# Starting the output projection inside the attention tail: the first two attention tiles are split on the Pool engine and the first projection tile is issued before the last head products

A Trainium2 kernel in raw Bass, reviewed for correctness before it was run.

## The reference

~~~python
import numpy as np
import jax
import jax.numpy as jnp
def _softmax(x, axis=-1):
    return jax.nn.softmax(x, axis=axis)
def _gelu(x):
    return jax.nn.gelu(x, approximate=True)
def _silu(x):
    return jax.nn.silu(x)
def _sigmoid(x):
    return jax.nn.sigmoid(x)
def _layernorm(x, axis=-1, eps=1e-05):
    m = jnp.mean(x, axis=axis, keepdims=True)
    v = jnp.var(x, axis=axis, keepdims=True)
    return (x - m) / jnp.sqrt(v + eps)
def _scatter_add(tgt, idx, src, axis=0):
    return tgt.at[idx].add(src)
def _segment_sum(src, seg, n):
    return jax.ops.segment_sum(src, seg, n)
kernel_name = 'mk_lm_tower_d1_tok_ids2048_r4_fe0bb3'
def setup_inputs(seed: int=0):
    np.random.seed(seed)
    _w = jnp.asarray
    def _rec_inputs():
        import jax
        import jax.numpy as jnp
        _rk = jax.random.key(seed)
        x = jax.random.randint(jax.random.fold_in(_rk, 1), (2, 1024), 0, 127998, jnp.int32)
        return x
    x = _rec_inputs()
    def _L0_tok_setup():
        import jax, jax.numpy as jnp
        import numpy as np
        VOCAB = 32000
        D_MODEL = 512
        LATENT = 128
        NUM_HOT = 8000
        def _maps(hot_token_ids, vocab):
            hot_mask = jnp.zeros((vocab,), dtype=bool).at[hot_token_ids].set(True)
            tok2hot = jnp.full((vocab,), 0, dtype=jnp.int32).at[hot_token_ids].set(jnp.arange(hot_token_ids.shape[0], dtype=jnp.int32))
            tok2cold = jnp.cumsum((~hot_mask).astype(jnp.int32)) - 1
            tok2cold = jnp.clip(tok2cold, 0, None)
            return (hot_mask, tok2hot, tok2cold)
        key = jax.random.key(seed)
        k1, k2, k3, k4 = jax.random.split(key, 4)
        input_ids = jax.random.randint(k1, (4, 1024), 0, VOCAB, dtype=jnp.int64 if jax.config.jax_enable_x64 else jnp.int32)
        hot_token_ids = jnp.arange(NUM_HOT, dtype=jnp.int32)
        hot_emb_w = jax.random.normal(k2, (NUM_HOT, D_MODEL), dtype=jnp.float32)
        cold_emb_w = jax.random.normal(k3, (VOCAB - NUM_HOT, LATENT), dtype=jnp.float32)
        proj_w = jax.random.normal(k4, (D_MODEL, LATENT), dtype=jnp.float32) / np.sqrt(LATENT)
        return {'input_ids': input_ids, 'hot_token_ids': hot_token_ids, 'hot_emb_w': hot_emb_w, 'cold_emb_w': cold_emb_w, 'proj_w': proj_w}
    _L0_tok_all = _L0_tok_setup()
    _L0_tok_in = {k: v for k, v in _L0_tok_all.items() if k in ('hot_token_ids', 'hot_emb_w', 'cold_emb_w', 'proj_w')}
    del _L0_tok_all
    def _L0_attn_setup():
        import jax, jax.numpy as jnp
        import numpy as np
        import math
        D_MODEL = 512
        NUM_HEAD = 16
        HEAD_DIM = D_MODEL // NUM_HEAD
        def _trunc_normal(key, shape, std):
            return jax.random.truncated_normal(key, -3.0, 3.0, shape, dtype=jnp.float32) * std
        key = jax.random.key(seed)
        kx, kp, ko = jax.random.split(key, 3)
        b, s = (4, 512)
        x = jax.random.normal(kx, (b, s, D_MODEL), dtype=jnp.float32)
        sigma_p = math.sqrt(2.0 / (D_MODEL + 3 * D_MODEL))
        w_project = _trunc_normal(kp, (3 * D_MODEL, D_MODEL), sigma_p)
        sigma_o = math.sqrt(2.0 / (D_MODEL + D_MODEL))
        w_out = _trunc_normal(ko, (D_MODEL, D_MODEL), sigma_o)
        return {'x': x, 'w_project': w_project, 'w_out': w_out}
    _L0_attn_all = _L0_attn_setup()
    _L0_attn_in = {k: v for k, v in _L0_attn_all.items() if k in ('w_project', 'w_out')}
    del _L0_attn_all
    def _L0_ffn_setup():
        import jax, jax.numpy as jnp
        import numpy as np
        TOPK = 2
        NORM_TOPK = True
        SCALE = 1.0
        EPS = 1e-09
        key = jax.random.key(seed)
        ks = jax.random.split(key, 9)
        h, i, E = (512, 256, 16)
        std = 0.02
        return {'x': jax.random.normal(ks[0], (1, 512, h), jnp.float32), 'Wr': jax.random.normal(ks[1], (E, h), jnp.float32) * std, 'bias': jnp.zeros((E,), jnp.float32), 'Wg': jax.random.normal(ks[2], (E, h, i), jnp.float32) * std, 'Wu': jax.random.normal(ks[3], (E, h, i), jnp.float32) * std, 'Wd': jax.random.normal(ks[4], (E, i, h), jnp.float32) * std, 'sWg': jax.random.normal(ks[5], (h, i), jnp.float32) * std, 'sWu': jax.random.normal(ks[6], (h, i), jnp.float32) * std, 'sWd': jax.random.normal(ks[7], (i, h), jnp.float32) * std}
    _L0_ffn_all = _L0_ffn_setup()
    _L0_ffn_in = {k: v for k, v in _L0_ffn_all.items() if k in ('Wr', 'bias', 'Wg', 'Wu', 'Wd', 'sWg', 'sWu', 'sWd')}
    del _L0_ffn_all
    return {'x': x, 'L0_tok_hot_token_ids': _L0_tok_in['hot_token_ids'], 'L0_tok_hot_emb_w': _L0_tok_in['hot_emb_w'], 'L0_tok_cold_emb_w': _L0_tok_in['cold_emb_w'], 'L0_tok_proj_w': _L0_tok_in['proj_w'], 'L0_attn_w_project': _L0_attn_in['w_project'], 'L0_attn_w_out': _L0_attn_in['w_out'], 'L0_ffn_Wr': _L0_ffn_in['Wr'], 'L0_ffn_bias': _L0_ffn_in['bias'], 'L0_ffn_Wg': _L0_ffn_in['Wg'], 'L0_ffn_Wu': _L0_ffn_in['Wu'], 'L0_ffn_Wd': _L0_ffn_in['Wd'], 'L0_ffn_sWg': _L0_ffn_in['sWg'], 'L0_ffn_sWu': _L0_ffn_in['sWu'], 'L0_ffn_sWd': _L0_ffn_in['sWd']}
def reference(x, L0_tok_hot_token_ids, L0_tok_hot_emb_w, L0_tok_cold_emb_w, L0_tok_proj_w, L0_attn_w_project, L0_attn_w_out, L0_ffn_Wr, L0_ffn_bias, L0_ffn_Wg, L0_ffn_Wu, L0_ffn_Wd, L0_ffn_sWg, L0_ffn_sWu, L0_ffn_sWd):
    import jax
    import jax.numpy as jnp
    def _L0_tok_ref(input_ids, hot_token_ids, hot_emb_w, cold_emb_w, proj_w):
        import jax, jax.numpy as jnp
        import numpy as np
        VOCAB = 32000
        D_MODEL = 512
        LATENT = 128
        NUM_HOT = 8000
        def _maps(hot_token_ids, vocab):
            hot_mask = jnp.zeros((vocab,), dtype=bool).at[hot_token_ids].set(True)
            tok2hot = jnp.full((vocab,), 0, dtype=jnp.int32).at[hot_token_ids].set(jnp.arange(hot_token_ids.shape[0], dtype=jnp.int32))
            tok2cold = jnp.cumsum((~hot_mask).astype(jnp.int32)) - 1
            tok2cold = jnp.clip(tok2cold, 0, None)
            return (hot_mask, tok2hot, tok2cold)
        hot_mask, tok2hot, tok2cold = _maps(hot_token_ids, VOCAB)
        flat = input_ids.reshape(-1)
        is_hot = hot_mask[flat]
        hot_vec = hot_emb_w[tok2hot[flat]]
        cold_lat = cold_emb_w[tok2cold[flat]]
        cold_vec = cold_lat @ proj_w.T
        out = jnp.where(is_hot[:, None], hot_vec, cold_vec)
        return out.reshape(*input_ids.shape, D_MODEL)
    def _L0_attn_ref(x, w_project, w_out):
        import jax, jax.numpy as jnp
        import numpy as np
        import math
        D_MODEL = 512
        NUM_HEAD = 16
        HEAD_DIM = D_MODEL // NUM_HEAD
        def _trunc_normal(key, shape, std):
            return jax.random.truncated_normal(key, -3.0, 3.0, shape, dtype=jnp.float32) * std
        b, s, d = x.shape
        qkv = jnp.einsum('bsd,od->bso', x, w_project)
        qkv = qkv.reshape(b, s, 3, NUM_HEAD, HEAD_DIM)
        qkv = jnp.transpose(qkv, (2, 0, 3, 1, 4))
        q, k, v = (qkv[0], qkv[1], qkv[2])
        att = jnp.einsum('bhqd,bhkd->bhqk', q, k) / math.sqrt(HEAD_DIM)
        causal = jnp.triu(jnp.ones((s, s), dtype=bool), k=1)
        att = jnp.where(causal[None, None, :, :], jnp.float32(-1000000000.0), att)
        att = jax.nn.softmax(att, axis=-1)
        out = jnp.einsum('bhqk,bhkd->bhqd', att, v)
        out = jnp.transpose(out, (0, 2, 1, 3)).reshape(b, s, d)
        return jnp.einsum('bsd,od->bso', out, w_out)
    def _L0_ffn_ref(x, Wr, bias, Wg, Wu, Wd, sWg, sWu, sWd):
        import jax, jax.numpy as jnp
        import numpy as np
        TOPK = 2
        NORM_TOPK = True
        SCALE = 1.0
        EPS = 1e-09
        b, s, h = x.shape
        E = Wr.shape[0]
        xt = x.reshape(b * s, h)
        logits = xt @ Wr.T + bias
        probs = jax.nn.softmax(logits, axis=-1)
        topk_val, topk_idx = jax.lax.top_k(probs, TOPK)
        if NORM_TOPK:
            w = topk_val / (jnp.sum(topk_val, axis=-1, keepdims=True) + EPS)
        else:
            w = topk_val
        w = w * SCALE
        g = jnp.einsum('th,ehi->tei', xt, Wg)
        u = jnp.einsum('th,ehi->tei', xt, Wu)
        y = jnp.einsum('tei,eih->teh', jax.nn.silu(g) * u, Wd)
        oh = jax.nn.one_hot(topk_idx, E, dtype=x.dtype)
        routed = jnp.einsum('tke,tk,teh->th', oh, w, y)
        shared = jax.nn.silu(xt @ sWg) * (xt @ sWu) @ sWd
        return (routed + shared).reshape(b, s, h)
    h = _L0_tok_ref(x, L0_tok_hot_token_ids, L0_tok_hot_emb_w, L0_tok_cold_emb_w, L0_tok_proj_w)
    h = h + _L0_attn_ref(_layernorm(h, axis=-1), L0_attn_w_project, L0_attn_w_out)
    h = h + _L0_ffn_ref(_layernorm(h, axis=-1), L0_ffn_Wr, L0_ffn_bias, L0_ffn_Wg, L0_ffn_Wu, L0_ffn_Wd, L0_ffn_sWg, L0_ffn_sWu, L0_ffn_sWd)
    return h
_drawn_inputs = setup_inputs
def setup_inputs(seed=0):
    import zlib
    import numpy as np
    out = dict(_drawn_inputs(seed))
    spreads = {'L0_ffn_bias': (0.0, 2.0)}
    factors = {'L0_ffn_Wr': 10.629}
    for name, (base, spread) in spreads.items():
        noise = np.random.default_rng([zlib.crc32(name.encode()), seed]).standard_normal(out[name].shape)
        drawn = base * np.exp(spread * noise) if base else spread * noise
        out[name] = jnp.asarray(drawn.astype(out[name].dtype))
    for name, factor in factors.items():
        out[name] = (out[name] * factor).astype(out[name].dtype)
    return out
~~~

## The kernel before

This version passed the check below.

Parts that the change does not touch are left out, as marked.

~~~python
from contextlib import ExitStack
import concourse.bass as bass
from concourse import mybir
F32 = mybir.dt.float32
F32R = mybir.dt.float32r
BF16 = mybir.dt.bfloat16
I32 = mybir.dt.int32
U32 = mybir.dt.uint32
ALU = mybir.AluOpType
ACT = mybir.ActivationFunctionType
AX = mybir.AxisListType
P = 128
VOCAB, NUM_HOT, NUM_COLD = 32000, 8000, 24000
BATCH, SEQ, D = 2, 1024, 512
T = BATCH * SEQ
NT = T // P
KC = D // P
LATENT = 128
HEADS, HD = 16, 32
GROUPS, GH = HEADS // 4, 4
ATT_SCALE = float(HD) ** -0.5
QT = SEQ // P
LN_EPS = 1e-5
E, TOPK, FF = 16, 2, 256
W_EPS = 1e-9
HI = VOCAB // 256
HOT_P, HOT_C = 125, 64
SKIP = 100000.0
TILES = TOPK * T // P + E - 1
WRING = 6
EARLY_EXPERTS = 4
LAG = 2
EARLY_LOOKS = 11
FIRST_FILL = {7: 0, 8: 1, 9: 4, 11: 2, 12: 3, 13: 5}
SPLIT0 = 5
SLOT_RING = 6
SLOT0 = 6
PSLOTS = 2
ROUTED_RING = 8
X_RING = 16
GATHER_AHEAD = 14
ZERO_PARTS = 4
# ... lines 43 to 49 left out
def build(nc, a, out):
    ctx = ExitStack()
    with ctx:
        def sb(name, shape, dt=F32, where=ctx):
            return where.enter_context(nc.sbuf_tensor(name, shape, dt))
        def sem(name):
            return ctx.enter_context(nc.semaphore(name))
# ... lines 57 to 69 left out
        psum = ctx.enter_context(nc.psum_tensor("psum", [P, 8, 512], F32))
        def bank(i, n=1):
            return psum[:, i:i + n, :].rearrange("p a n -> p (a n)")
        xn2_dram = nc.dram_tensor("xn2_scratch", [T, D], F32, kind="Internal").ap()
        h_dram = nc.dram_tensor("h_scratch", [T, D], F32, kind="Internal").ap()
# ... lines 75 to 335 left out
        BATCHES = 4
        PER = NT // BATCHES
        HEAD = 16
        STACKED = 16 * 8 * GH
        STEPS = QT * GH
        FILLS = 6
        NARROW = STEPS // 2
# ... lines 343 to 349 left out
        UB = len(banks)
        UCOPY = {e: sum(copier(*x) == e for x in banks) for e in ("act", "dve")}
# ... lines 352 to 379 left out
        def att_sp(sp):
            for u in range(1, 2 * GROUPS):
                if u % 2 and u < 2 * GROUPS - 1:
                    sp.wait_ge(s_wqlo, KC * (u // 2 + 1))
                    load_wq(sp, u // 2 + 1)
                sp.wait_ge(s_S, HEAD + (u - 1) * STEPS + NARROW)
                for side in range(2):
                    stack_half(sp, u, side, 0)
                if u % 2 and u < 2 * GROUPS - 1:
                    sp.wait_ge(s_fill, HEAD + FILLS * (u + 1))
                    load_wv(sp, u // 2 + 1)
# ... lines 391 to 397 left out
        def split_part(pool, u, side, half):
# ... lines 399 to 404 left out
            pool.tensor_tensor(part_lo[:, side, c], full[:, side, :],
                               part_hi[:, side, c].bitcast(F32), ALU.subtract).then_inc(s_lo, 1)
        def split_rows_in(pool, u, half, c, part="both"):
            if u == 1 and half == 0:
                pool.wait_ge(s_xC, 12)
            elif u == 1 and c == 0:
                pool.wait_ge(s_xC, NT)
                pool.wait_ge(s_xpused, 1)
# ... lines 413 to 426 left out
            pool.wait_ge(s_xphi, n)
            pool.tensor_tensor(x_lo[:, c, :], src, x_hi[:, c, :].bitcast(F32), ALU.subtract).then_inc(s_xplo, 1)
        def split_weights_in(pool, u, c):
            g = u // 2
# ... lines 431 to 437 left out
            pool.wait_ge(s_wqhi, 4 * g + c + 1)
            pool.tensor_tensor(wq_lo[:, c, :], src, wq_hi[:, c, :].bitcast(F32), ALU.subtract).then_inc(s_wqlo, 1)
        def att_pool(pool):
            for u in range(1, 2 * GROUPS):
                for c in range(KC):
                    if u % 2 == 0:
# ... lines 444 to 452 left out
        def fill_evac(eng, who, u, f, b):
            src = bank(7)
            n = HEAD + FILLS * u + f + 1
            if f in (0, 2) and who == "act":
                eng.wait_ge(s_fill, n)
                eng.wait_ge(s_lo, HEAD + 4 * u + (1 if f else -1))
                eng.activation(full[:, 0, :], src, ACT.Copy, scale=-ATT_SCALE).then_inc(s_fact, 1)
            if f in (1, 3) and who == "dve":
                eng.wait_ge(s_fill, n)
                eng.wait_ge(s_lo, HEAD + 4 * u + (2 if f == 3 else 0))
                eng.tensor_copy(full[:, 1, :], src).then_inc(s_fdve, 1)
            if f in (4, 5) and who == ("act", "dve")[f - 4]:
                eng.wait_ge(s_fill, n)
                eng.wait_ge(s_PV, HEAD + (u - 1) * QT)
                dst = v_unit[b][:, 4 * (f - 4):4 * (f - 4) + 4, :].rearrange("p a n -> p (a n)")
                if who == "act":
# ... lines 469 to 483 left out
        def first_low(dve, c):
# ... lines 485 to 488 left out
            if side < 2:
                dve.wait_ge(s_hi, HEAD + 2 * half + side + 1)
                if side == 0:
                    dve.scalar_tensor_tensor(out=part_lo[:, 0, cols], in0=bank(7), scalar=-ATT_SCALE,
                                             in1=part_hi[:, 0, cols].bitcast(F32), op0=ALU.mult,
                                             op1=ALU.subtract).then_inc(s_lo, 1)
                else:
                    dve.tensor_tensor(part_lo[:, 1, cols], bank(7), part_hi[:, 1, cols].bitcast(F32),
                                      ALU.subtract).then_inc(s_lo, 1)
            elif half == 1:
                dve.wait_ge(s_fill, HEAD + n + 1)
# ... lines 500 to 519 left out
        def fill_piece(pe, u, b, f, k, loads):
# ... lines 521 to 524 left out
                pe.wait_ge(copied, HEAD + 3 * u + count)
            if f < 4:
                side, half = f % 2, f // 2
                if side == 0:
                    pe.wait_ge(s_wqlo, 4 * (u // 2) + k + 1)
                    pe.wait_ge(s_xplo, 8 * (u - 1) + 4 * half + k + 1)
                for t, (w, x) in enumerate(((wq_hi, x_lo), (wq_hi, x_hi), (wq_lo, x_hi))):
                    mm = pe.matmul(bank(7), w[:, k, side * P:(side + 1) * P], x[:, k, :],
                                   start=(k == 0 and t == 0), stop=(k == KC - 1 and t == 2), skip_group_check=True)
                if side == 1 and k < KC - 1:
                    mm.then_inc(s_xpused, 1)
            else:
                mm = value_products(pe, b, f, k)
            if k == KC - 1:
                mm.then_inc(s_fill, 1)
        def value_products(pe, b, f, k):
            t0 = b * SEQ + ((f - 4) * 4 + k) * P
            for c in range(KC):
                mm = pe.matmul(bank(7)[:, k * P:(k + 1) * P], xnT[:, c, t0:t0 + P],
                               w_unit[:, c, 2 * P:3 * P], start=(c == 0), stop=(c == KC - 1))
            return mm
        def att_pe(pe):
            def scores(u, b, n):
                i, h = n // GH, n % GH
                if n < 2:
                    pe.wait_ge(s_E, HEAD + u * STEPS - 1)
                elif n < 4:
                    pe.wait_ge(s_E, HEAD + u * STEPS)
                elif n < NARROW:
                    pe.wait_ge(s_E, HEAD + u * STEPS + n - 3)
                elif n == NARROW:
                    pe.wait_ge(s_E, HEAD + u * STEPS + n - 2)
                else:
                    pe.wait_ge(s_E, HEAD + u * STEPS + n - 1)
                dst = score_bank(n)
                if n == NARROW:
                    pe.wait_ge(s_high[b], STACKED * (u // 2 + 1))
                qs = q_stack[:, h, i * P:(i + 1) * P]
                for c0, ks in ((0, k_low[b]), (512, k_high))[0:1 if n < NARROW else 2]:
                    c1 = min(max((i + 1) * P, c0 + 256), c0 + 512)
                    mm = pe.matmul(dst[:, c0:c1], qs, ks[:, h, 0:c1 - c0], start=True, stop=True)
                mm.then_inc(s_S, 1)
            def turn(u, n):
# ... lines 568 to 576 left out
            def heads(u, b, i):
                last = bank_no(i, GH - 1, turned_banks(i) - 1) + 1
                for e, s in (("act", s_Ca), ("dve", s_Cd)):
                    pe.wait_ge(s, HEAD + u * UCOPY[e] + copies(e, last))
                pe.wait_ge(s_AT, HEAD + u * QT + i)
                for j in range(i + 1):
                    for h in range(GH):
                        pe.matmul(bank(6)[32 * h:32 * h + 32, 0:P], v_unit[b][:, j, 32 * h:32 * h + 32],
                                  probsT[i % 2][:, h, j * P:(j + 1) * P], start=(j == 0), stop=(j == i))
                pe.wait_ge(s_Z, HEAD + u * QT + i + 1)
                pe.transpose(bank(6)[:, P:2 * P], z_inv[:, i % 2, :, :].rearrange("p h d -> p (h d)"),
                             ident[:, :]).then_inc(s_PV, 1)
            def unit(u, b, g, prev, nxt):
                for n in range(STEPS):
                    if n + 2 < NARROW:
                        scores(u, b, n + 2)
                    elif NARROW <= n + 1 < STEPS:
                        scores(u, b, n + 1)
                    elif n + 1 == STEPS and nxt:
                        first_scores(u + 1, 1 - b, g + b)
                    if n >= 1:
                        turn(u, n - 1)
                    elif prev:
                        turn(u - 1, STEPS - 1)
                    if nxt and 0 <= (n - 2) // 5 < FILLS and (n - 2) % 5 < KC:
                        fill_piece(pe, u + 1, 1 - b, (n - 2) // 5, (n - 2) % 5, 16 * (g + 1 + b))
                    if n % GH == 2:
                        if n > GH:
                            heads(u, b, n // GH - 1)
                        elif prev:
                            heads(u - 1, 1 - b, QT - 1)
            def first_scores(u, b, g):
                pe.wait_ge(s_low[b], STACKED * (g + 1))
                pe.wait_ge(s_fact, HEAD + 3 * u + 3)
                pe.wait_ge(s_fdve, HEAD + 3 * u + 3)
                scores(u, b, 0)
                scores(u, b, 1)
            first_scores(0, 0, 0)
            unit(0, 0, 0, False, True)
            for g in range(GROUPS - 1):
                unit(2 * g + 1, 1, g, True, True)
                unit(2 * g + 2, 0, g + 1, True, True)
            last = 2 * GROUPS - 1
            unit(last, 1, GROUPS - 1, True, False)
            turn(last, STEPS - 1)
            heads(last, 1, QT - 1)
        def copy_turned(eng, who, u, n):
            i, h = n // GH, n % GH
            for k in range(turned_banks(i)):
                if copier(i, h, k) != who:
                    continue
                m = bank_no(i, h, k)
                eng.wait_ge(s_T, HEAD + u * UB + m + 1)
                eng.wait_ge(s_PV, HEAD + u * QT + i - 1)
                c0, c1 = 4 * k * P, min(4 * k + 4, i + 1) * P
                dst, src = probsT[i % 2][:, h, c0:c1], bank(4 + m % 2)[:, 0:c1 - c0]
                if who == "act":
                    eng.copy(dst, src).then_inc(s_Ca, 1)
                else:
                    eng.tensor_copy(dst, src).then_inc(s_Cd, 1)
        def att_act(act):
            def exp(u, n):
                i, h = n // GH, n % GH
                act.wait_ge(s_M, HEAD + u * STEPS + n + 1)
                if n >= 2:
                    j, k = (n - 2) // GH, (n - 2) % GH
                    act.wait_ge(s_T, HEAD + u * UB + bank_no(j, k, turned_banks(j) - 1) + 1)
                else:
                    act.wait_ge(s_T, HEAD + u * UB - (2 if n == 0 else 0))
                act.wait_ge(s_Z, HEAD + u * QT + i - 1)
                act.activation(probs[n % PSLOTS][:, 0:(i + 1) * P], score_bank(n)[:, 0:(i + 1) * P], ACT.Exp,
                               bias=nmax[:, n % 4:n % 4 + 1], scale=-1.0,
                               accum_out=z_sum[:, i % 2, h:h + 1]).then_inc(s_E, 1)
            def z_row(u, i):
                act.wait_ge(s_PV, HEAD + u * QT + i + 1)
                act.wait_ge(s_AT, HEAD + u * QT + i - 1)
                act.copy(z_rows[:, i % 2, :], bank(6)[:, P:2 * P]).then_inc(s_ZR, 1)
            def unit(u, b, prev, nxt):
                for n in range(STEPS):
# ... lines 656 to 659 left out
                    exp(u, n)
                    if nxt and (n - 2) % 5 == 4 % 5 and 0 <= (n - 2) // 5 - 0 < FILLS:
                        fill_evac(act, "act", u + 1, (n - 2) // 5 - 0, 1 - b)
                    if n % GH == 3:
                        if n > GH:
                            z_row(u, n // GH - 1)
                        elif prev:
                            z_row(u - 1, QT - 1)
            unit(0, 0, False, True)
            for g in range(GROUPS - 1):
                unit(2 * g + 1, 1, True, True)
                unit(2 * g + 2, 0, True, True)
            last = 2 * GROUPS - 1
            unit(last, 1, True, False)
            for n in (STEPS - 2, STEPS - 1):
                copy_turned(act, "act", last, n)
            z_row(last, QT - 1)
        def att_dve(dve):
            def row_max(u, n):
# ... lines 679 to 681 left out
                row = score_bank(n)[:, 0:(i + 1) * P]
                dve.tensor_tensor_reduce(out=row, in0=row, in1=mask_row[:, (QT - 1 - i) * P:QT * P], scale=1.0,
                                         scalar=3.0e38, op0=ALU.add, op1=ALU.min,
                                         accum_out=nmax[:, n % 4:n % 4 + 1]).then_inc(s_M, 1)
            def z_invert(u, i):
                dve.wait_ge(s_E, HEAD + u * STEPS + GH * i + GH)
                dve.wait_ge(s_PV, HEAD + u * QT + i - 1)
                dve.reciprocal(z_rec[:, i % 2, :], z_sum[:, i % 2, :]).then_inc(s_Zr, 1)
                dve.wait_ge(s_Zr, HEAD + u * QT + i + 1)
                dve.tensor_copy(z_inv[:, i % 2, :, :],
                                z_rec[:, i % 2, :].unsqueeze(2).to_broadcast([P, GH, HD])).then_inc(s_Z, 1)
            def normalize(u, b, i, g):
                dve.wait_ge(s_ZR, HEAD + u * QT + i + 1)
                dst = attnT[:, g * T + b * SEQ + i * P:g * T + b * SEQ + (i + 1) * P]
                dve.tensor_tensor(dst, bank(6)[:, 0:P], z_rows[:, i % 2, :], ALU.mult).then_inc(s_AT, 1)
            def unit(u, b, g, pg, nxt):
                for n in range(STEPS):
                    row_max(u, n)
                    if nxt and (n - 2) % 5 == 4 % 5 and 0 <= (n - 2) // 5 - 0 < FILLS:
                        fill_evac(dve, "dve", u + 1, (n - 2) // 5 - 0, 1 - b)
                    if n >= 2:
# ... lines 703 to 705 left out
                    if n % GH == 0:
                        if n:
                            z_invert(u, n // GH - 1)
                        elif pg is not None:
                            z_invert(u - 1, QT - 1)
                    if n % GH == 3:
                        if n > GH:
                            normalize(u, b, n // GH - 1, g)
                        elif pg is not None:
                            normalize(u - 1, 1 - b, QT - 1, pg)
            unit(0, 0, 0, None, True)
            for g in range(GROUPS - 1):
                unit(2 * g + 1, 1, g, g, True)
                unit(2 * g + 2, 0, g + 1, g, True)
            last = 2 * GROUPS - 1
            unit(last, 1, GROUPS - 1, GROUPS - 1, False)
            for n in (STEPS - 2, STEPS - 1):
                copy_turned(dve, "dve", last, n)
            z_invert(last, QT - 1)
            normalize(last, 1, QT - 1, GROUPS - 1)
        def inv_std(pool, c):
            pool.wait_ge(s_var, c + 1)
# ... lines 728 to 731 left out
        ATT_DONE = HEAD + 2 * GROUPS * QT
        LAST = TILES - 1
        SHARED = NT
        PLANNED = 5
        EXPERTS_PLANNED = 2
        SLOTS_TO = [0, 3, 8, 13, 18, 23, 28, 32]
        def attn_tile(c):
            return attnT[:, :].rearrange("p (g t) -> p g t", g=GROUPS)[:, :, c * P:(c + 1) * P]
        def moe_sp(sp):
            units = 2 * GROUPS
            sp.wait_ge(s_hst, 16 * NT)
            sp.wait_ge(s_fill, HEAD + FILLS * units)
            sp.wait_ge(s_low[1], STACKED * GROUPS)
            sp.wait_ge(s_high[1], STACKED * GROUPS)
            sp.wait_ge(s_fact, HEAD + FILLS // 2 * units)
            sp.wait_ge(s_fdve, HEAD + FILLS // 2 * units)
            sp.wait_ge(s_S, HEAD + STEPS * (units - 1))
            sp.wait_ge(s_PV, HEAD + QT * (units - 1))
            sp.dma_start(wo[:, :, :], a["woT"]).then_inc(s_wo, 16)
            for c in range(NT):
                if c == NT - KC:
                    sp.wait_ge(s_wolo, KC)
                sp.dma_start(acc[:, c, :], h_dram[c * P:(c + 1) * P, :]).then_inc(s_hl[c // 4], 16)
            sp.dma_start(wr[:, :, :], a["wrT"]).then_inc(s_rtw, 16)
            sp.dma_start(bias[:, :], a["bias"]).then_inc(s_rtw, 16)
            sp.wait_ge(s_AT, ATT_DONE)
            sp.dma_start(ws_full[:, 0:KC, :], a["sgu"]).then_inc(s_sw, 16)
            sp.dma_start(ws_full[:, KC:KC + 2, :], a["sd"]).then_inc(s_sw, 16)
# ... lines 760 to 769 left out
            def store(c):
                sp.wait_ge(s_acc, c + 1)
                sp.dma_start(out[c * P:(c + 1) * P, :], acc[:, c, :]).then_inc(s_out, 16)
            sp.wait_ge(s_op, NT)
            sp.wait_ge(s_wslo, NT)
            for e in range(EARLY_EXPERTS):
# ... lines 776 to 783 left out
                        load(e)
            sp.dma_start(out[T:T + P, :], acc[:, NT - 1, :]).then_inc(s_pad, 16)
            for e in range(EARLY_EXPERTS, WRING):
                ready(e)
            sp.wait_ge(s_plan, PLANNED)
            for e in range(WRING, E):
                done = sp.value_load(tiles_to_i[0:1, e - WRING:e - WRING + 1], min_val=0, max_val=TILES)
                sp.wait_ge(s_y, done + SHARED)
                load(e)
                if e > WRING:
                    ready(e - 1)
            ready(E - 1)
            for s in range(2):
                sp.wait_ge(s_yadd[s], 16 * ((TILES + 1 - s) // 2))
        def moe_pool(pool):
            pool.wait_ge(s_wo, 16)
            for k in range(KC):
                pool.tensor_copy(wo_hi[:, k, :], wo[:, k, :]).then_inc(s_wohi, 1)
                pool.wait_ge(s_wohi, k + 1)
                pool.tensor_tensor(wo_lo[:, k, :], wo[:, k, :], wo_hi[:, k, :].bitcast(F32),
                                   ALU.subtract).then_inc(s_wolo, 1)
            def split_weights(c):
                w = (KC + 2) * D // NT
                part = lambda x: x.rearrange("p k n -> p (k n)")[:, c * w:(c + 1) * w]
                if c == 0:
                    pool.wait_ge(s_sw, 32)
                pool.tensor_copy(part(ws_hi[:, :, :]), part(ws_full[:, 0:KC + 2, :])).then_inc(s_wshi, 1)
                pool.wait_ge(s_wshi, c + 1)
                pool.tensor_tensor(part(ws_lo[:, :, :]), part(ws_full[:, 0:KC + 2, :]),
                                   part(ws_hi[:, :, :]).bitcast(F32), ALU.subtract).then_inc(s_wslo, 1)
            def split_rows(c):
                s = c % 2
                src = xnT[:, :, c * P:(c + 1) * P]
                pool.wait_ge(s_x2C, c + 1)
                if c >= 2:
                    pool.wait_ge(s_gu, c - 1)
                hi = xs_hi[:, s, :].rearrange("p (k n) -> p k n", k=KC)
                lo = xs_lo[:, s, :].rearrange("p (k n) -> p k n", k=KC)
                pool.tensor_copy(hi, src).then_inc(s_xshi, 1)
                pool.wait_ge(s_xshi, c + 1)
                pool.tensor_tensor(lo, src, hi.bitcast(F32), ALU.subtract).then_inc(s_xslo, 1)
            for c in range(NT):
                pool.wait_ge(s_var2, c + 1)
# ... lines 827 to 863 left out
                pool.indirect_dma_start(
                    out=out, out_offset=bass.IndirectOffsetOnAxis(ap=slot_out[:, j:j + 1], axis=0),
                    in_=y_rows[j % ROUTED_RING], in_offset=None, bounds_check=T + P - 1, oob_is_err=True,
                    compute_op=ALU.add).then_inc(s_yadd[j % 2], 16)
            for j in range(X_RING // 2):
                gather(j)
            pool.wait_ge(s_out, 16 * NT)
            pool.wait_ge(s_pad, 16)
            passed(pool)
            for j in range(X_RING // 2, GATHER_AHEAD):
                gather(j)
            for j in range(TILES):
                if j + GATHER_AHEAD < TILES:
                    gather(j + GATHER_AHEAD)
                add(j)
        def moe_act(act):
            def router_exp(q):
                r = slice(q * (NT // 2), (q + 1) * (NT // 2))
                act.wait_ge(s_shift, q + 1)
                act.activation(probs_e[:, r, :], logits[:, r, :], ACT.Exp).then_inc(s_exp, 1)
            def attention_high(c):
                if c >= 2:
                    act.wait_ge(s_op, c - 1)
                act.copy(at_hi[:, c % 2, :].rearrange("p (g n) -> p g n", g=GROUPS),
                         attn_tile(c)).then_inc(s_athi, 1)
            act.wait_ge(s_AT, ATT_DONE)
            for c in range(4):
                attention_high(c)
            for c in range(NT):
                act.wait_ge(s_x2T, c + 1)
                act.copy(xnT[:, :, c * P:(c + 1) * P],
                         bank(2 + c % 2).rearrange("p (k n) -> p k n", k=KC)).then_inc(s_x2C, 1)
                if c + 4 < NT:
                    attention_high(c + 4)
                if c == NT // 2 + 2:
                    router_exp(0)
            def silu(n, p):
                act.wait_ge(s_gu, n + 1)
                if not isinstance(n, int) or n >= 2:
                    act.wait_ge(s_gated, n - 1)
                act.activation(silu_g[:, p, :], bank(2 + p)[:, 0:FF], ACT.Silu).then_inc(s_silu, 1)
            def turn_copy(n, p):
                act.wait_ge(s_gT, n + 1)
                if not isinstance(n, int) or n >= 2:
                    act.wait_ge(s_y, n - 1)
                act.copy(gated_T[:, p, :], bank(4 + p)[:, 0:FF]).then_inc(s_gC, 1)
            def turn_high(n):
                act.wait_ge(s_gT, n + 1)
# ... lines 912 to 966 left out
        def moe_dve(dve):
            step = Chain(dve, s_dve2)
            def residual(c):
                s = c % 2
                dve.wait_ge(s_op, c + 1)
                dve.wait_ge(s_hl[c // 4], 64)
                step(dve.tensor_tensor(acc[:, c, :], acc[:, c, :], bank(s), ALU.add))
# ... lines 974 to 976 left out
            def norm2(c):
# ... lines 978 to 982 left out
                dve.tensor_scalar(xn2[:, s, :], acc[:, c, :], mv2[:, s, 0:1], rstd2[:, s:s + 1],
                                  ALU.subtract, ALU.mult).then_inc(s_xn2, 1)
            def logit(c):
                dve.wait_ge(s_lg, c + 1)
# ... lines 987 to 990 left out
                return x.unsqueeze(2).to_broadcast([P, tiles, E])
            def half_tiles(q):
                return slice(q * (NT // 2), (q + 1) * (NT // 2))
            def router_shift(q):
                r = half_tiles(q)
                dve.wait_ge(s_lgc, (q + 1) * (NT // 2))
                step(dve.tensor_reduce(row_red[:, r], logits[:, r, :], AX.X, ALU.max))
                dve.tensor_tensor(logits[:, r, :], logits[:, r, :], over_e(row_red[:, r], NT // 2),
                                  ALU.subtract).then_inc(s_shift, 1)
            def router_probs(q):
                r = half_tiles(q)
                dve.wait_ge(s_exp, q + 1)
                step(dve.tensor_reduce(row_red[:, r], probs_e[:, r, :], AX.X, ALU.add))
                step(dve.reciprocal(row_red[:, r], row_red[:, r]))
                step(dve.tensor_tensor(probs_e[:, r, :], probs_e[:, r, :], over_e(row_red[:, r], NT // 2), ALU.mult))
            def top2(c0, c1):
                for c in range(c0, c1):
                    step(dve.max(top_v[:, c, :], probs_e[:, c, :]))
                    step(dve.max_index(top_i[:, c, :], top_v[:, c, :], probs_e[:, c, :]))
            def attention_low(c):
                dve.wait_ge(s_athi, c + 1)
                if c == 0:
                    dve.wait_ge(s_AT, ATT_DONE)
                if c >= 2:
                    dve.wait_ge(s_op, c - 1)
                four = [x[:, c % 2, :].rearrange("p (g n) -> p g n", g=GROUPS) for x in (at_lo, at_hi)]
                dve.tensor_tensor(four[0], attn_tile(c), four[1].bitcast(F32), ALU.subtract).then_inc(s_atlo, 1)
            attention_low(0)
            for c in range(NT + 3):
                if c + 1 < NT:
                    attention_low(c + 1)
                if c < NT:
                    residual(c)
                if 1 <= c <= NT:
                    norm2(c - 1)
                if c >= 3:
                    logit(c - 3)
                if c == NT // 2 + 2:
                    router_shift(0)
                if c == NT // 2 + 3:
                    router_probs(0)
                if NT // 2 + 4 <= c < NT:
                    top2(2 * (c - NT // 2 - 4), 2 * (c - NT // 2 - 4) + 2)
            def choice_weights():
                step(dve.tensor_tensor(w_sum[:, :], top_v[:, :, 0], top_v[:, :, 1], ALU.add))
                step(dve.tensor_scalar(w_sum[:, :], w_sum[:, :], W_EPS, None, ALU.add))
                step(dve.reciprocal(w_sum[:, :], w_sum[:, :]))
                step(dve.tensor_tensor(w_top[:, :, :], top_v[:, :, 0:TOPK],
                                       w_sum[:, :].unsqueeze(2).to_broadcast([P, NT, TOPK]), ALU.mult))
            def choices():
                step(dve.tensor_copy(top_f[:, :, :], top_i[:, :, 0:TOPK]))
# ... lines 1042 to 1045 left out
            def places():
# ... lines 1047 to 1055 left out
                step(dve.tensor_reduce(tiles_to[:, :], cmp_e[:, :, :], AX.X, ALU.add))
                step(dve.tensor_tensor(base_e[:, :], tiles_to[:, :], tiles_e[:, :], ALU.subtract))
                step(dve.tensor_scalar(base_e[:, :], base_e[:, :], float(P), None, ALU.mult))
                dve.tensor_copy(tiles_to_i[:, :], tiles_to[:, :]).then_inc(s_plan, 1)
# ... lines 1060 to 1077 left out
            def first_tiles():
                je = [P, TILES, E]
                step(dve.tensor_tensor(first_e[:, :], tiles_to[:, :], tiles_e[:, :], ALU.subtract))
                step(dve.tensor_tensor(cmp_j[:, :, :], first_e[:, :].unsqueeze(1).to_broadcast(je),
                                       iota_j[:, :].unsqueeze(2).to_broadcast(je), ALU.is_equal))
# ... lines 1083 to 1114 left out
            def turn_low(n):
                dve.wait_ge(s_gshi, n + 1)
                dve.tensor_tensor(gs_lo[:, n % 2, :], bank(4 + n % 2)[:, 0:FF], gs_hi[:, n % 2, :].bitcast(F32),
                                  ALU.subtract).then_inc(s_gC, 1)
            def shared_add(c):
                dve.wait_ge(s_y, c + 1)
                dve.tensor_tensor(acc[:, c, :], acc[:, c, :], bank(6 + c % 2), ALU.add).then_inc(s_acc, 1)
            dve.wait_ge(s_moec, 8)
            def weight_low(j, part):
# ... lines 1124 to 1129 left out
                dve.tensor_tensor(w_lo[j % 2][:, k, :].rearrange("p k n -> p (k n)"),
                                  w_gu[:, bass.ds(slot, 1), k, :].rearrange("p o k n -> p (o k n)"),
                                  w_hi[j % 2][:, k, :].rearrange("p k n -> p (k n)").bitcast(F32),
                                  ALU.subtract).then_inc(s_wlow, 1)
            def row_low(j):
                if j > LAST:
                    return
                dve.wait_ge(s_xhi, j + 1)
                dve.tensor_tensor(xs_lo[:, j % 2, :], bank(j % 2), xs_hi[:, j % 2, :].bitcast(F32),
                                  ALU.subtract).then_inc(s_xC2, 1)
            for n in range(SHARED):
                if n >= 1:
# ... lines 1142 to 1181 left out
                gate(SHARED + j, j % 2)
                row_low(j + 2)
                weight_low(j + 2, 0)
                if j == 0:
                    first_tiles()
                if j == 1:
                    adds_needed()
        def moe_pe(pe):
            def shared_gate_up(n, k0, k1):
                p = n % 2
                if k0 == 0:
                    pe.wait_ge(s_xslo, n + 1)
                    if n >= 2:
                        pe.wait_ge(s_gated, n - 1)
                for k in range(k0, k1):
                    for t, (x, w) in enumerate(((xs_hi, ws_hi), (xs_lo, ws_hi), (xs_hi, ws_lo))):
                        mm = pe.matmul(bank(2 + p), x[:, p, k * P:(k + 1) * P], w[:, k, :],
                                       start=(k == 0 and t == 0), stop=(k == KC - 1 and t == 2),
                                       skip_group_check=True)
                if k1 == KC:
                    mm.then_inc(s_gu, 1)
            pe.wait_ge(s_AT, ATT_DONE)
            pe.wait_ge(s_wolo, KC)
            for c in range(NT + 3):
                if c < NT:
                    if c >= 2:
                        pe.wait_ge(s_var2, c - 1)
                    pe.wait_ge(s_atlo, c + 1)
                    for g in range(GROUPS):
                        for t, (x, w) in enumerate(((at_hi, wo_hi), (at_lo, wo_hi), (at_hi, wo_lo))):
                            mm = pe.matmul(bank(c % 2), x[:, c % 2, g * P:(g + 1) * P], w[:, g, :],
                                           start=(g == 0 and t == 0), stop=(g == GROUPS - 1 and t == 2))
                    mm.then_inc(s_op, 1)
                if 2 <= c <= NT + 1:
                    t = c - 2
                    pe.wait_ge(s_xn2, t + 1)
                    if t >= 2:
                        pe.wait_ge(s_x2C, t - 1)
                    for k in range(KC):
                        mm = pe.transpose(bank(2 + t % 2)[:, k * P:(k + 1) * P], xn2[:, t % 2, k * P:(k + 1) * P],
                                          ident[:, :])
                    mm.then_inc(s_x2T, 1)
                if c == NT + 1:
                    pe.wait_ge(s_wslo, NT)
                    pe.wait_ge(s_x2C, NT - 1)
                    shared_gate_up(0, 0, KC)
                if c >= 3:
                    t = c - 3
                    if t == 0:
                        pe.wait_ge(s_rtw, 32)
                    pe.wait_ge(s_x2C, t + 1)
                    if t >= 2:
                        pe.wait_ge(s_lgc, t - 1)
                    for k in range(KC):
# ... lines 1236 to 1257 left out
            def routed_gate_up(j, k0, k1):
# ... lines 1259 to 1263 left out
                for k in range(k0, k1):
                    for t, (x, w) in enumerate(((xs_hi, w_hi), (xs_lo, w_hi), (xs_hi, w_lo))):
                        mm = pe.matmul(bank(2 + p), x[:, p, k * P:(k + 1) * P], w[p][:, k, :],
                                       start=(k == 0 and t == 0), stop=(k == KC - 1 and t == 2),
                                       skip_group_check=True)
                if k1 == KC:
# ... lines 1270 to 1277 left out
            def shared_down(n):
# ... lines 1279 to 1282 left out
                for k in range(2):
                    for t, (g, w) in enumerate(((gs_hi, ws_hi), (gs_lo, ws_hi), (gs_hi, ws_lo))):
                        mm = pe.matmul(bank(6 + p), g[:, p, k * P:(k + 1) * P], w[:, KC + k, :],
                                       start=(k == 0 and t == 0), stop=(k == 1 and t == 2))
                mm.then_inc(s_y, 1)
            for n in range(SHARED):
# ... lines 1289 to 1367 left out
        def _(pool):
# ... lines 1369 to 1394 left out
            pool.affine_select(out=tri_bf[:, :], in_=tri_bf[:, :], compare_op=ALU.is_gt, fill=0.0, base=0,
                               pattern=[[1, P]], channel_multiplier=-1).then_inc(s_const, 1)
            own = mask_row[:, (QT - 1) * P:QT * P]
            pool.affine_select(out=own, in_=own, compare_op=ALU.is_ge, fill=1e9, base=0,
                               pattern=[[-1, P]], channel_multiplier=1).then_inc(s_const, 1)
# ... lines 1400 to 1453 left out
        def _(dve):
# ... lines 1455 to 1462 left out
            dve.wait_ge(s_in, 16)
            def split_ids(raw, f, wrap, ints, hi, lo, clamp):
                step(dve.tensor_copy(f[:, :], raw[:, :]))
                step(dve.tensor_scalar(wrap[:, :], f[:, :], 0.0, float(VOCAB), ALU.is_lt, ALU.mult))
# ... lines 1467 to 1530 left out
            def norm(c):
# ... lines 1532 to 1535 left out
                dve.tensor_scalar(xn[:, s, :], hot_vec[c][:, :], mv[:, s, 0:1], rstd[:, s:s + 1],
                                  ALU.subtract, ALU.mult).then_inc(s_xn, 1)
            for c in range(EARLY_LOOKS):
                look_up(c)
# ... lines 1540 to 1646 left out
def kernel(**inputs):
# ... lines 1648 to 1652 left out
    for name, x in layouts({k: np.asarray(v) for k, v in inputs.items()}).items():
        arrays[f"in_{name}"] = x
        aps[name] = nc.dram_tensor(f"in_{name}", x.shape, mybir.dt.from_np(x.dtype), kind="ExternalInput").ap()
    out = nc.dram_tensor("out_0", (T + P, D), F32, kind="ExternalOutput").ap()
# ... lines 1657 to 1660 left out
~~~

## The change

The first output-projection tiles need only batch 0 of the attention result, which is complete one unit before attention ends. The change has the Pool engine split tiles 0 and 1 into high and low parts during the last unit, using the idle time after it splits `wo`. TensorE then runs projection tile 0 between the last turn and the last `heads` call, where it would otherwise wait for copies and reciprocals. ScalarE and VectorE keep the split for tiles 2 to 15, and a shared `output_tile` helper serves both places.

~~~diff
--- before.py
+++ after.py
@@ -542,8 +542,15 @@
             for c in range(KC):
                 mm = pe.matmul(bank(7)[:, k * P:(k + 1) * P], xnT[:, c, t0:t0 + P],
                                w_unit[:, c, 2 * P:3 * P], start=(c == 0), stop=(c == KC - 1))
             return mm
+        def output_tile(pe, c):
+            pe.wait_ge(s_atlo, c + 1)
+            for g in range(GROUPS):
+                for t, (x, w) in enumerate(((at_hi, wo_hi), (at_lo, wo_hi), (at_hi, wo_lo))):
+                    mm = pe.matmul(bank(c % 2), x[:, c % 2, g * P:(g + 1) * P], w[:, g, :],
+                                   start=(g == 0 and t == 0), stop=(g == GROUPS - 1 and t == 2))
+            mm.then_inc(s_op, 1)
         def att_pe(pe):
             def scores(u, b, n):
                 i, h = n // GH, n % GH
                 if n < 2:
@@ -618,8 +625,10 @@
                 unit(2 * g + 2, 0, g + 1, True, True)
             last = 2 * GROUPS - 1
             unit(last, 1, GROUPS - 1, True, False)
             turn(last, STEPS - 1)
+            pe.wait_ge(s_wolo, KC)
+            output_tile(pe, 0)
             heads(last, 1, QT - 1)
         def copy_turned(eng, who, u, n):
             i, h = n // GH, n % GH
             for k in range(turned_banks(i)):
@@ -801,8 +810,14 @@
                 pool.tensor_copy(wo_hi[:, k, :], wo[:, k, :]).then_inc(s_wohi, 1)
                 pool.wait_ge(s_wohi, k + 1)
                 pool.tensor_tensor(wo_lo[:, k, :], wo[:, k, :], wo_hi[:, k, :].bitcast(F32),
                                    ALU.subtract).then_inc(s_wolo, 1)
+            pool.wait_ge(s_AT, HEAD + (2 * GROUPS - 1) * QT)
+            for c in range(2):
+                hi, lo = [x[:, c, :].rearrange("p (g n) -> p g n", g=GROUPS) for x in (at_hi, at_lo)]
+                pool.tensor_copy(hi, attn_tile(c)).then_inc(s_athi, 1)
+                pool.wait_ge(s_athi, c + 1)
+                pool.tensor_tensor(lo, attn_tile(c), hi.bitcast(F32), ALU.subtract).then_inc(s_atlo, 1)
             def split_weights(c):
                 w = (KC + 2) * D // NT
                 part = lambda x: x.rearrange("p k n -> p (k n)")[:, c * w:(c + 1) * w]
                 if c == 0:
@@ -881,14 +896,13 @@
                 r = slice(q * (NT // 2), (q + 1) * (NT // 2))
                 act.wait_ge(s_shift, q + 1)
                 act.activation(probs_e[:, r, :], logits[:, r, :], ACT.Exp).then_inc(s_exp, 1)
             def attention_high(c):
-                if c >= 2:
-                    act.wait_ge(s_op, c - 1)
+                act.wait_ge(s_op, c - 1)
                 act.copy(at_hi[:, c % 2, :].rearrange("p (g n) -> p g n", g=GROUPS),
                          attn_tile(c)).then_inc(s_athi, 1)
             act.wait_ge(s_AT, ATT_DONE)
-            for c in range(4):
+            for c in range(2, 4):
                 attention_high(c)
             for c in range(NT):
                 act.wait_ge(s_x2T, c + 1)
                 act.copy(xnT[:, :, c * P:(c + 1) * P],
@@ -1008,17 +1022,15 @@
                     step(dve.max(top_v[:, c, :], probs_e[:, c, :]))
                     step(dve.max_index(top_i[:, c, :], top_v[:, c, :], probs_e[:, c, :]))
             def attention_low(c):
                 dve.wait_ge(s_athi, c + 1)
-                if c == 0:
+                if c == 2:
                     dve.wait_ge(s_AT, ATT_DONE)
-                if c >= 2:
-                    dve.wait_ge(s_op, c - 1)
+                dve.wait_ge(s_op, c - 1)
                 four = [x[:, c % 2, :].rearrange("p (g n) -> p g n", g=GROUPS) for x in (at_lo, at_hi)]
                 dve.tensor_tensor(four[0], attn_tile(c), four[1].bitcast(F32), ALU.subtract).then_inc(s_atlo, 1)
-            attention_low(0)
             for c in range(NT + 3):
-                if c + 1 < NT:
+                if 2 <= c + 1 < NT:
                     attention_low(c + 1)
                 if c < NT:
                     residual(c)
                 if 1 <= c <= NT:
@@ -1199,20 +1211,15 @@
                                        start=(k == 0 and t == 0), stop=(k == KC - 1 and t == 2),
                                        skip_group_check=True)
                 if k1 == KC:
                     mm.then_inc(s_gu, 1)
-            pe.wait_ge(s_AT, ATT_DONE)
-            pe.wait_ge(s_wolo, KC)
-            for c in range(NT + 3):
+            for c in range(1, NT + 3):
                 if c < NT:
+                    if c == 2:
+                        pe.wait_ge(s_AT, ATT_DONE)
                     if c >= 2:
                         pe.wait_ge(s_var2, c - 1)
-                    pe.wait_ge(s_atlo, c + 1)
-                    for g in range(GROUPS):
-                        for t, (x, w) in enumerate(((at_hi, wo_hi), (at_lo, wo_hi), (at_hi, wo_lo))):
-                            mm = pe.matmul(bank(c % 2), x[:, c % 2, g * P:(g + 1) * P], w[:, g, :],
-                                           start=(g == 0 and t == 0), stop=(g == GROUPS - 1 and t == 2))
-                    mm.then_inc(s_op, 1)
+                    output_tile(pe, c)
                 if 2 <= c <= NT + 1:
                     t = c - 2
                     pe.wait_ge(s_xn2, t + 1)
                     if t >= 2:
~~~

## The check

The check is the build for the chip, then a run in the instruction-level simulator with its race detector on. The run must end, and the outputs must be finite and agree with the reference within bounds. The ways it can end:

A. it passes
B. a data race: two accesses to the same memory (SBUF, PSUM or DRAM) that nothing orders, a PSUM bank conflict among them
C. a semaphore race: a wait that different increments can meet, or an increment or clear that is not ordered with a wait and can change what the wait sees
D. deadlock or hang: instructions wait on each other for ever, whether the build finds the cycle, the simulator stops, or the run times out
E. NaN or inf turns up in an output or on the way
F. wrong values: finite, but they differ from the reference by more than the check allows
G. a read of memory that was never written or still holds another tile's data, or an access out of bounds
H. the build refuses the kernel: no space, an operand or instruction that the hardware rules do not allow, or a check of the builder such as low-precision accumulation
I. the chip stops the program with an error

## The review, before the run

**Source data.** `attn_tile(0)` and `attn_tile(1)` are batch 0, rows 0 to 255, over all four groups. Their last writer is `normalize` of unit 6. Pool waits `s_AT >= HEAD + (2 * GROUPS - 1) * QT`, which covers units 0 to 6. Unit 7 writes batch 1 columns only. Safe.

**PSUM bank 0.** The step-to-bank map is hidden. The waits in `scores` imply single banks for narrow steps and pairs 0-1 and 2-3 for wide steps. The last user of banks 0 and 1 is then step 30. `turn(last, STEPS - 1)` precedes the new tile and transposes the exp output, so it must wait for `s_E`. Banks 4 to 6 serve the tail and do not meet banks 0 and 1. Probably safe.

**Weights.** PE waits `s_wolo >= KC` before tile 0. Safe.

**Progress.** Pool's new wait is met at step 3 of unit 7, and Pool owes unit 7 nothing. PE's tile 0 needs only Pool. ACT tile 2 needs `s_op >= 1`, which comes before the last `heads`. No cycle.

**Slot reuse.** `at_hi[:, 0]` and `at_lo[:, 0]` are rewritten for tile 2 after `s_op >= 1`, and slot 1 for tile 3 after `s_op >= 2`. Safe for the data in slot 0; in slot 1 only if the `s_atlo >= 2` that tile 1 waits for means lo0 and lo1.

**Counts.** `s_athi` and `s_atlo` each get 2 increments from Pool and 14 from ACT or DVE, 16 in all. `s_op` is still 16. The totals match.

**Who increments.** This is the weak place. Both semaphores had one producer engine; now each has two. A count names a tile only if increments 1 and 2 always come before increment 3.

Pool's order is hi0 (`s_athi`), lo0 (`s_atlo`), hi1 (`s_athi`), `pool.wait_ge(s_athi, c + 1)` with value 2, then lo1 (`s_atlo`).

ACT increments `s_athi` for tile 2 after `s_AT >= ATT_DONE` and `act.wait_ge(s_op, c - 1)`, that is `s_op >= 1`. `s_op` = 1 follows PE tile 0, which waited only for `s_atlo >= 1`, so only hi0 and lo0 are behind it. `ATT_DONE` runs through PE `heads`, ACT `z_row` and DVE `normalize`; none of the visible waits there concerns Pool's second tile. So ACT's hi2 is not ordered after Pool's hi1. Pool's wait for `s_athi >= 2` can be met by hi0+hi1 or by hi0+hi2. In the second case lo1 would read `at_hi[:, 1]` before it has landed.

`s_atlo` has the same defect. DVE's `attention_low(2)` waits `s_athi >= 3`, `ATT_DONE` and `s_op >= 1`. The first proves that hi1 is done, but nothing proves lo1. PE's `output_tile(pe, 1)` waits `s_atlo >= 2`, which lo0+lo2 can meet as well as lo0+lo1. The old waits on `s_op` guarded slot reuse; they do not order the count between engines.

By timing, Pool should finish tile 1 tens of microseconds earlier, so the values should come out right. A detector that works from ordering does not accept timing. The attention code keeps per-engine counters (`s_Ca`/`s_Cd`, `s_fact`/`s_fdve`) for split work, which this change does not do. Having ACT wait for `s_atlo >= 2` before tile 2 would close both cases.

**Aliasing.** `at_hi` and `at_lo` were first written after `ATT_DONE` and are now written during unit 7. Their allocation is not shown. Pool inherits, through `s_wo`, the SP waits on fills, stacks, `s_S` and `s_PV` up to unit 6. If either buffer overlies `probsT`, `probs` or `k_high`, that is a data race.

**Operands and numerics.** Pool already performs the same copy and subtract on F32R views for `wo` and `xs`. The three-term product is unchanged and PSUM still starts cleanly per tile.

Least trust: the shared counts of `s_athi` and `s_atlo` at the hand-over from tile 1 to tile 2.

A 21%, B 15%, C 57%, D 2%, E 0.5%, F 2%, G 1%, H 1%, I 0.5%.

Forecast: C.

## The result

The version failed with a semaphore race.

~~~text
SemaphoreRace: Activation (I-5103) increments semaphore 106:attention_tile_high_ready from 2 to 3 and is not ordered after Pool (I-1684)'s wait for it >= 2, which can be met by Pool (I-1682) (incremented it to 2) and also by this update: on hardware the wait may pass after either.
~~~

## The repair

A later version passed the same check. Against the failing version:

~~~diff
--- before.py
+++ after.py
@@ -895,18 +895,19 @@
             def router_exp(q):
                 r = slice(q * (NT // 2), (q + 1) * (NT // 2))
                 act.wait_ge(s_shift, q + 1)
                 act.activation(probs_e[:, r, :], logits[:, r, :], ACT.Exp).then_inc(s_exp, 1)
             def attention_high(c):
                 act.wait_ge(s_op, c - 1)
                 act.copy(at_hi[:, c % 2, :].rearrange("p (g n) -> p g n", g=GROUPS),
                          attn_tile(c)).then_inc(s_athi, 1)
             act.wait_ge(s_AT, ATT_DONE)
+            act.wait_ge(s_atlo, 2)
             for c in range(2, 4):
                 attention_high(c)
             for c in range(NT):
                 act.wait_ge(s_x2T, c + 1)
                 act.copy(xnT[:, :, c * P:(c + 1) * P],
                          bank(2 + c % 2).rearrange("p (k n) -> p k n", k=KC)).then_inc(s_x2C, 1)
                 if c + 4 < NT:
                     attention_high(c + 4)
                 if c == NT // 2 + 2:
~~~

## Why

**The fault.** The change gives `s_athi`, the semaphore the message calls `attention_tile_high_ready`, a second producer engine. Pool increments it for tiles 0 and 1, and ScalarE increments it for tiles 2 to 15. Nothing orders ScalarE's first increment after Pool's second one or after the wait that follows it.

Pool's loop is `for c in range(2)`. On the trip c = 0, `pool.tensor_copy(hi, attn_tile(c)).then_inc(s_athi, 1)` takes the count to 1. On c = 1 the same line takes it to 2, and `pool.wait_ge(s_athi, c + 1)` waits for 2. That is the only Pool wait on `s_athi` at 2, so it is I-1684, and the copy before it is I-1682.

The first ScalarE increment is `attention_high(2)`, which takes the count from 2 to 3 in the order the tool records. This is I-5103. It stands behind two waits:

- `act.wait_ge(s_AT, ATT_DONE)` depends on TensorE, ScalarE and VectorE finishing the last unit. In the lines shown, none of that work waits for Pool's tile 1.
- `act.wait_ge(s_op, c - 1)` is `s_op >= 1`. That follows TensorE's tile 0, which waited only for `s_atlo >= 1`, so of Pool's two trips only c = 0 lies behind it.

ScalarE may therefore increment while Pool is still in trip c = 1. A count of 2 then means either tiles 0 and 1, or tiles 0 and 2. This is the tool's "can be met by Pool (I-1682) (incremented it to 2) and also by this update".

By the same reading `s_atlo` is ambiguous too. `attention_low(2)` waits for `s_athi >= 3`, which covers Pool's second copy but not its second subtraction. The wait `s_atlo >= 2` in `output_tile(pe, 1)` could then be met without tile 1's low part. The message does not report this.

**The repair.** One line does it: `act.wait_ge(s_atlo, 2)`, placed before `for c in range(2, 4)`.

Pool's second increment of `s_atlo` comes from the subtraction after `pool.wait_ge(s_athi, c + 1)` on c = 1. VectorE cannot supply that count early: its first increment waits for `s_athi >= 3`, and that now needs ScalarE's copy of tile 2, which stands behind the new wait. So `s_atlo >= 2` can only mean Pool's two subtractions, and ScalarE's increments come after Pool's wait.

The same chain orders VectorE's first `s_atlo` increment after Pool's second, which closes the second ambiguity. It adds no cycle, since in the lines shown Pool's tile 1 needs nothing that ScalarE issues after the new wait.

This is a true ordering and cures the fault. Nothing else in the repair changes. The early projection tile, the Pool split and the loop bounds stay, and the repaired version passes, so none of them had to be undone; what was missing was the ordering at the hand-over.

**Not settled.** The runs do not show whether the tool would have reported `s_atlo` after `s_athi`. They also give no timing for how far ahead Pool runs.

## On a chip

No chip run is shown. By the code, a Pool delayed past the end of attention could let the projection of tile 1 read an unfinished `at_lo` slot and give wrong values with no error; the Pool wait the tool names may matter less, since the GPSIMD Engine Reference gives each core its own 16 partitions and its warning about consecutive Pool instructions concerns partitions another core wrote; nothing shown proves that the wait could be left out. How likely such a delay is rests on nothing shown: Pool's new wait opens early in the last unit, so the usual order is probably the right one.

## The review in hindsight

The review was right, with the tool's own pair of instructions. The deciding step was to ask, for each semaphore with a new producer, what stands behind the next producer's first increment. It found that `s_op` = 1 "follows PE tile 0, which waited only for `s_atlo >= 1`, so only hi0 and lo0 are behind it", and so "ACT's hi2 is not ordered after Pool's hi1". It noted that the totals still matched and did not stop there. The wait it proposed, `s_atlo >= 2` on ScalarE before tile 2, is the one the repair adds.

Two statements went further than the code. "Pool should finish tile 1 tens of microseconds earlier" has no measurement behind it. "In the second case lo1 would read `at_hi[:, 1]` before it has landed" leaves out that Pool is also the writer, each core on its own partitions. The stronger hazard was the one it gave next, TensorE's wait on `s_atlo`. The open doubts about bank 0 and aliasing raised no report in the repaired version.

## What to carry to other kernels

When part of a loop moves to another engine, check every semaphore the moved trips increment: equal totals do not show that a count still names the same trip. Where the moved trips come first, check that the new engine's last increment is ordered before the old engine's first, or that each engine has its own count. A wait that guards buffer reuse, such as `s_op >= 1` here, may reach back to only some of the moved trips. If one wait at the hand-over is to give the order, check that only the first engine can have supplied the count it waits for, and that the order reaches every semaphore the two engines share.
